# A change to a kernel

A Trainium2 kernel in raw Bass. Each change is traced through the code before it is run; then its result is given, and at the end why.

## The inputs

The reference program's inputs, by name, type and shape:

~~~text
x: float32 [2, 1024, 256]
ctx_1024: float32 [2, 77, 256]
mask_Bx1x1xS2_bf1: bool [2, 1, 1, 77]
mask_BxS2_ik0: int32 [2, 77]
g_xattn: float32 [2]
g_ffn: float32 [2]
L0_xattn_Wq: float32 [256, 256]
L0_xattn_bq: float32 [256]
L0_xattn_Wk: float32 [256, 256]
L0_xattn_bk: float32 [256]
L0_xattn_Wv: float32 [256, 256]
L0_xattn_bv: float32 [256]
L0_xattn_Wo: float32 [256, 256]
L0_xattn_bo: float32 [256]
L0_ffn_sW1: float32 [1, 256, 1024]
L0_ffn_sb1: float32 [1, 1024]
L0_ffn_sW2: float32 [1, 1024, 256]
L0_ffn_sb2: float32 [1, 256]
L0_ffn_rW1: float32 [15, 256, 512]
L0_ffn_rb1: float32 [15, 512]
L0_ffn_rW2: float32 [15, 512, 256]
L0_ffn_rb2: float32 [15, 256]
L0_ffn_gW: float32 [256, 15]
L0_ffn_gb: float32 [15]
L1_xattn_q_w: float32 [256, 256]
L1_xattn_q_b: float32 [256]
L1_xattn_k_w: float32 [256, 256]
L1_xattn_k_b: float32 [256]
L1_xattn_v_w: float32 [256, 256]
L1_xattn_v_b: float32 [256]
L1_ffn_Wg: float32 [256, 8]
L1_ffn_bg: float32 [8]
L1_ffn_W1: float32 [8, 256, 512]
L1_ffn_b1: float32 [8, 512]
L1_ffn_W2: float32 [8, 512, 256]
L1_ffn_b2: float32 [8, 256]
~~~

## The kernel

This version passes the check below. Parts that the changes do not touch are left out, as marked.

~~~python
from contextlib import ExitStack
import numpy as np
import concourse.bass as bass
from concourse import mybir
F32 = mybir.dt.float32
F16 = mybir.dt.float16
BF16 = mybir.dt.bfloat16
I32 = mybir.dt.int32
U8 = mybir.dt.uint8
ACT = mybir.ActivationFunctionType
ALU = mybir.AluOpType
AX_X = mybir.AxisListType.X
P = 128
D = 256
DC = D // P
B = 2
S = 1024
NT = B * S // P
TB = NT // B
KEYS = 77
HEADS = 16
# ... lines 22 to 27 stand in the diff
WPART = WCOLS // 2
BCOLS = HID + D
WSCALE = 16.0
MASKED = -1e30
EPS = 1e-5
LAYERS = [
# ... lines 34 to 39 stand in the diff
MAXE = max(c["experts"] + c["shared"] for c in LAYERS)
SLOT_TILES = max(routed_tiles(n) + c["shared"] * NT for n, c in enumerate(LAYERS))
class Unit:
    def __init__(self, k, c):
# ... lines 44 to 48 left out
    def shifted(self, d):
        return Unit(self.k, self.c + d)
def run_pipeline(eng, step, n_units, lead, lag, pause=None, at_pause=None):
    lo, hi = lag, n_units - lead
    hi = lo + (hi - lo) // 2 * 2
    def peeled(n):
        if n == pause:
            at_pause()
        step(Unit(0, n), lambda d: 0 <= n + d < n_units)
    for n in range(-lead, lo):
        peeled(n)
    cuts = [lo, hi]
    if pause is not None and lo <= pause < hi:
        assert (pause - lo) % 2 == 0
        cuts = [lo, pause, hi]
    for start, end in zip(cuts, cuts[1:]):
        if start == pause:
            at_pause()
        if end > start:
            with eng.Fori(0, (end - start) // 2) as k:
                for c in (start, start + 1):
                    step(Unit(k, c), lambda d: True)
    for n in range(hi, n_units + lag):
        peeled(n)
class Chain:
    def __init__(self, eng, sem, base=0):
        self.eng, self.sem, self.base, self.n = eng, sem, base, 0
    def __call__(self, ins):
        self.n += 1
        ins.then_inc(self.sem, 1)
        self.eng.wait_ge(self.sem, self.base + self.n)
class Build:
# ... lines 81 to 84 left out
    def sem(self, name):
        handle = self.nc.alloc_semaphore(name=name)
        self.sems.append(handle)
        return handle
# ... lines 89 to 93 left out
    def sb(self, name, shape, dt):
        return self.ctx.enter_context(self.nc.sbuf_tensor(name, shape, dt))
    def persistent(self):
        nc, sb = self.nc, self.sb
        self.x = sb("x_all", [P, NT, D], F32)
        self.mv = sb("mean_var", [P, NT, 2], F32)
        self.rstd = sb("rstd", [P, NT], F32)
        self.ident = sb("ident", [P, P], F32)
        self.ones_row = sb("ones_row", [1, P], F32)
        self.ones_bf = sb("ones_bf", [P, P], BF16)
        self.before = sb("before", [P, P], BF16)
        self.ones16 = sb("ones16", [2, P], F16)
# ... lines 106 to 111 stand in the diff
        d = nc.dram_tensor
        self.xg = d("expert_rows_in", (SLOT_TILES * P, D), F32).ap()
        self.yg = d("expert_rows_out", (SLOT_TILES * P, D), F32).ap()
        self.bg = d("expert_biases", (MAXE, 2, BCOLS), F16).ap()
    def start(self):
        nc = self.nc
        with ExitStack() as tmp:
            zeros = tmp.enter_context(nc.sbuf_tensor("zeros", [P, 2 * D], F32))
            stats = tmp.enter_context(nc.sbuf_tensor("stats0", [P, NT, 6], F32))
            s_x, s_g, s_zero, s_fill = self.sem("x_loaded"), self.sem("gates_loaded"), self.sem("zero_ready"), self.sem("slots_filled")
            s_c, s_c2, s_v = self.sem("const_step"), self.sem("const_dve"), self.sem("stats0_step")
# ... lines 123 to 125 left out
            def _(sp):
# ... lines 127 to 132 left out
                with sp.Fori(0, SLOT_TILES // 2) as t:
                    sp.dma_start(self.xg[bass.ds(t * (2 * P), 2 * P), :].rearrange("(a p) d -> p a d", p=P),
# ... lines 135 to 139 left out
            def _(pool):
                step = Chain(pool, s_c)
                nc.gpsimd.memset(zeros[:], 0.0).then_inc(s_zero, 1)
                step(nc.gpsimd.memset(self.ident[:], 0.0))
                step(nc.gpsimd.affine_select(out=self.ident[:], in_=self.ident[:], compare_op=ALU.not_equal, fill=1.0,
                                             base=0, pattern=[[-1, P]], channel_multiplier=1))
                step(nc.gpsimd.memset(self.ones_bf[:], 1.0))
                step(nc.gpsimd.affine_select(out=self.before[:], in_=self.ones_bf[:], compare_op=ALU.is_gt, fill=0.0,
                                             base=0, pattern=[[1, P]], channel_multiplier=-1))
                step(nc.gpsimd.memset(self.head_mask[:], 1.0))
                step(nc.gpsimd.affine_select(out=self.head_mask[:], in_=self.head_mask[:], compare_op=ALU.is_ge,
# ... lines 151 to 156 stand in the diff
                pool.wait_ge(s_v, 2 * NT + 1)
                step(nc.gpsimd.tensor_tensor(self.rstd[:], self.rstd[:], self.half[:], ALU.pow))
            @block.scalar
            def _(act):
# ... lines 161 to 164 left out
            def _(dve):
                dve.wait_ge(s_x, 64)
                for t in range(NT):
                    nc.vector.bn_stats(stats[:, t, :], self.x[:, t, :]).then_inc(s_v, 1)
                dve.wait_ge(s_v, NT)
                for t in range(NT):
                    nc.vector.bn_aggr(self.mv[:, t, :], stats[:, t, :]).then_inc(s_v, 1)
                dve.wait_ge(s_v, 2 * NT)
                nc.vector.tensor_scalar(self.rstd[:], self.mv[:, :, 1], EPS, None, ALU.add).then_inc(s_v, 1)
                dve.wait_ge(s_v, 2 * NT + 1)
    def keep_row(self, dve, ready, ready_at, step, base, x_new, row, stats, mv1, T):
# ... lines 176 to 178 left out
        dve.wait_ge(step, base + 1)
        nc.vector.tensor_scalar(row, x_new[:], 0.0, None, ALU.add)
        nc.vector.bn_aggr(mv1[:], stats[:]).then_inc(step, 1)
        dve.wait_ge(step, base + 2)
        nc.vector.tensor_scalar(self.mv[:, bass.ds(T, 1), :].rearrange("p a d -> p (a d)"), mv1[:], 0.0, None,
                                ALU.add).then_inc(step, 1)
    def store(self):
        s_out = self.sem("out_stored")
# ... lines 187 to 194 left out
    def attention(self, L):
        nc, cfg, ins = self.nc, LAYERS[L], self.ins
        out_proj = cfg["out_proj"]
        n_exp = cfg["experts"] + cfg["shared"]
        pre = f"l{L}_"
        sem = lambda name: self.sem(pre + name)
        with ExitStack() as tmp:
            sb = lambda name, shape, dt: tmp.enter_context(nc.sbuf_tensor(pre + name, shape, dt))
            psb = lambda name, shape: tmp.enter_context(nc.psum_tensor(pre + name, shape, F32))
# ... lines 204 to 212 stand in the diff
                pss = lambda name, shape: setup.enter_context(nc.psum_tensor(pre + name, shape, F32))
# ... lines 214 to 219 stand in the diff
                b_f = sbs("b_f", [MAXE, BCOLS], F32)
# ... lines 221 to 229 stand in the diff
                def _(sp):
                    loads = [(ctx_t, split(ins["ctx_t"])), (wk, split(ins[f"wk{L}"])), (wv, split(ins[f"wv{L}"])),
                             (bk, ins[f"bk{L}"]), (bv, ins[f"bv{L}"]), (m_raw, ins[f"mask{L}"]),
                             (wq, split(ins[f"wq{L}"])), (bq, ins[f"bq{L}"])]
                    if out_proj:
                        loads += [(wo, split(ins["wo0"])), (bo, ins["bo0"])]
                    for dst, src in loads:
                        sp.dma_start(dst[:], src).then_inc(s_ld, 16)
# ... lines 238 to 241 left out
                n_loads = 16 * (10 if out_proj else 8)
                @block.tensor
                def _(pe):
                    pe.wait_ge(s_ld, n_loads)
                    for j in range(DC):
                        for c in range(DC):
                            mm = nc.tensor.matmul(ps_k[:, j, 0:B * KEYS], wk[:, c, j * P:(j + 1) * P], ctx_t[:, c, :],
# ... lines 249 to 259 stand in the diff
                        act.wait_ge(s_k, j + 1)
                        nc.scalar.activation(kt[:, j, :], ps_k[:, j, 0:B * KEYS], ACT.Identity,
                                             bias=bk[:, j:j + 1]).then_inc(s_kt, 1)
                    act.wait_ge(s_b, 16)
                    nc.scalar.mul(b_f[0:n_exp, :], b_f[0:n_exp, :], WSCALE).then_inc(s_bs, 1)
                    act.wait_ge(s_bs, 1)
# ... lines 266 to 274 stand in the diff
                        nc.vector.tensor_scalar(m_f[:], m_raw[:], 0.0, MASKED, ALU.is_gt, ALU.mult).then_inc(s_d, 1)
                    dve.wait_ge(s_d, 2)
                    for b in range(B):
                        row = m_f[:, b * KEYS:(b + 1) * KEYS].unsqueeze(1).broadcast_to([1, HQ, KEYS])
                        nc.vector.tensor_copy(mask_row[:, b], row).then_inc(s_d, 1)
                    dve.wait_ge(s_bs, 2)
                    nc.vector.tensor_tensor(b_s[0:n_exp, 1, :], b_f[0:n_exp, :], b_s[0:n_exp, 0, :],
# ... lines 282 to 289 stand in the diff
                            src = kt[:, j, b * KEYS:(b + 1) * KEYS].unsqueeze(1).broadcast_to([P, 8, KEYS])
                            msk = self.head_mask[:].unsqueeze(2).broadcast_to([P, 8, KEYS])
                            dst = keys_bd[:, b, 2 * j:2 * j + 2].rearrange("p q h k -> p (q h) k")
                            nc.vector.tensor_tensor(dst, src, msk, ALU.mult).then_inc(s_bd, 1)
# ... lines 294 to 319 stand in the diff
            @block.sync
            def _(sp):
                def load(e, has):
                    for m in range(2):
                        sp.wait_ge(s["w_low"], e.n * 2 + m + 1)
                        sp.dma_start(stage[:, m, :], ins[f"weights{L}"][bass.ds(e.n, 1), :, m * WPART:(m + 1) * WPART]
                                     .rearrange("e p n -> p (e n)")).then_inc(s_stage[m], 16)
                run_pipeline(sp, load, n_exp, 0, 0)
            @block.gpsimd
            def _(pool):
                pool.wait_ge(s["rstd_step"], 1)
                nc.gpsimd.tensor_tensor(self.rstd[:], self.rstd[:], self.half[:], ALU.pow).then_inc(s["rstd_step"], 1)
                pool.wait_ge(s["rstd_step"], 2)
# ... lines 333 to 387 stand in the diff
                                             keys_bd[:, a.u, q].rearrange("p h k -> p (h k)"), start=True, stop=False)
# ... lines 389 to 436 stand in the diff
                        dve.wait_ge(s["w_high"], e * 2 + m + 1)
                        high, low = (self.weights[:, bass.ds(e, 1), w, m * WPART:(m + 1) * WPART].rearrange("p a n -> p (a n)") for w in (0, 1))
                        nc.vector.scalar_tensor_tensor(out=low, in0=stage[:, m, :], scalar=WSCALE, in1=high,
                                                       op0=ALU.mult, op1=ALU.subtract).then_inc(s["w_low"], 1)
                def update(c):
# ... lines 442 to 488 stand in the diff
    def route(self, L):
        nc, cfg, ins = self.nc, LAYERS[L], self.ins
        E, K, shared = cfg["experts"], cfg["topk"], cfg["shared"]
        R = routed_tiles(L)
        pre = f"l{L}_"
        sem = lambda name: self.sem(pre + name)
        self.layer_ctx = ExitStack()
        keep = lambda name, shape, dt: self.layer_ctx.enter_context(nc.sbuf_tensor(pre + name, shape, dt))
        self.xn = keep("xn_all", [P, NT, D], F32)
        self.slots = keep("slots", [P, NT, K], I32)
        self.gate = keep("gate", [P, NT, K], F32)
        with ExitStack() as tmp:
            sb = lambda name, shape, dt: tmp.enter_context(nc.sbuf_tensor(pre + name, shape, dt))
            psb = lambda name, shape: tmp.enter_context(nc.psum_tensor(pre + name, shape, F32))
            wg, bg = sb("wg", [P, DC, E], F32), sb("bg_row", [1, E], F32)
            xn, xn_t = sb("r_xn", [P, 2, D], F32), sb("r_xn_t", [P, 2, DC, P], F32)
            logits = sb("logits", [P, NT, E], F32)
            ps_xt, ps_l = psb("r_ps_xt", [P, 2, 512]), psb("r_ps_l", [P, 2, 512])
            s = {n: sem("r_" + n) for n in ("params", "xn_ready", "turned", "xn_t_ready", "logits_done", "logits_kept")}
            s_row = [sem("r_rows_stored0"), sem("r_rows_stored1")]
            with nc.Block() as block:
                @block.sync
                def _(sp):
                    sp.dma_start(wg[:], ins[f"wg{L}"].rearrange("(c p) e -> p c e", p=P)).then_inc(s["params"], 16)
                    sp.dma_start(bg[:], ins[f"bg{L}"]).then_inc(s["params"], 16)
                    if shared:
                        def rows(t, has):
                            sp.wait_ge(s["xn_ready"], t.n + 1)
                            for h in range(shared):
                                sp.dma_start(self.xg[bass.ds((h * NT + t.n) * P, P), :], xn[:, t.u, :]).then_inc(s_row[t.u], 16)
                        for u in range(2):
                            sp.sem_inc(s_row[u], 16 * shared)
                        run_pipeline(sp, rows, NT, 0, 0)
# ... lines 522 to 524 left out
                def _(pe):
                    pe.wait_ge(s["params"], 32)
                    def step(t, has):
                        if has(1):
                            a = t.shifted(1)
                            pe.wait_ge(s["xn_ready"], a.n + 1)
                            for j in range(DC):
                                mm = nc.tensor.transpose(ps_xt[:, a.u, j * P:(j + 1) * P], xn[:, a.u, j * P:(j + 1) * P], self.ident[:])
                            mm.then_inc(s["turned"], 1)
                        if has(0):
                            pe.wait_ge(s["xn_t_ready"], t.n + 1)
                            pe.wait_ge(s["logits_kept"], t.n + 1)
                            for j in range(DC):
                                nc.tensor.matmul(ps_l[:, t.u, 0:E], xn_t[:, t.u, j, :], wg[:, j, :], start=(j == 0), stop=False)
                            nc.tensor.matmul(ps_l[:, t.u, 0:E], self.ones_row[:], bg[:], start=False, stop=True).then_inc(s["logits_done"], 1)
                    run_pipeline(pe, step, NT, 1, 0)
                @block.scalar
                def _(act):
                    def step(t, has):
                        act.wait_ge(s["turned"], t.n + 1)
                        nc.scalar.copy(xn_t[:, t.u].rearrange("p c t -> p (c t)"), ps_xt[:, t.u, 0:D]).then_inc(s["xn_t_ready"], 1)
                    run_pipeline(act, step, NT, 0, 0)
                @block.vector
                def _(dve):
                    dve.sem_inc(s["logits_kept"], 2)
                    def step(t, has):
                        if has(2):
                            a = t.shifted(2)
                            row = self.x[:, bass.ds(a.n, 1), :].rearrange("p a d -> p (a d)")
                            if not (isinstance(t.n, int) and t.n < 0):
                                dve.wait_ge(s["turned"], t.n + 1)
                                if shared:
                                    dve.wait_ge(s_row[t.u], 16 * shared * (t.i + 2))
                            for dst in (xn[:, a.u, :], self.xn[:, bass.ds(a.n, 1), :].rearrange("p a d -> p (a d)")):
                                ins_ = nc.vector.tensor_scalar(dst, row, self.mv[:, bass.ds(a.n, 1), 0], self.rstd[:, bass.ds(a.n, 1)],
                                                               ALU.subtract, ALU.mult)
                            ins_.then_inc(s["xn_ready"], 1)
                        if has(0):
                            dve.wait_ge(s["logits_done"], t.n + 1)
                            nc.vector.tensor_scalar(logits[:, bass.ds(t.n, 1), :].rearrange("p a e -> p (a e)"), ps_l[:, t.u, 0:E],
                                                    0.0, None, ALU.add).then_inc(s["logits_kept"], 1)
# ... lines 566 to 574 left out
            ends, first = sb("ends", [P, E], F32), sb("first_slot", [P, E], F32)
# ... lines 576 to 580 left out
            q = {n: sem("q_" + n) for n in ("shifted", "exp", "mask", "rank", "iota", "step")}
            bc = lambda ap: ap.unsqueeze(2).broadcast_to([P, NT, E])
            with nc.Block() as block:
# ... lines 584 to 591 left out
                def _(act):
                    act.wait_ge(q["shifted"], 1)
                    nc.scalar.activation(prob[:], prob[:], ACT.Exp, scale=cfg["inv_temp"]).then_inc(q["exp"], 1)
                @block.tensor
                def _(pe):
# ... lines 597 to 603 left out
                    for t in range(NT):
                        mm = nc.tensor.matmul(ps_tot[:, 0:E], self.ones_bf[:], mask[:, t, :], start=(t == 0), stop=(t == NT - 1))
                    mm.then_inc(q["rank"], 1)
                @block.vector
                def _(dve):
                    v, step = nc.vector, Chain(dve, q["step"])
                    step(v.tensor_reduce(mx[:], logits[:], AX_X, ALU.max))
                    v.tensor_tensor(prob[:], logits[:], bc(mx[:]), ALU.subtract).then_inc(q["shifted"], 1)
# ... lines 612 to 615 left out
                    for t in range(NT):
                        ins_ = v.max(out=top8[:, t, :], in_=prob[:, t, :])
                    step(ins_)
                    for t in range(NT):
                        ins_ = v.max_index(out=idx8[:, t, :], in_max=top8[:, t, :], in_values=prob[:, t, :])
# ... lines 621 to 623 left out
                    for j in range(K):
                        ins_ = v.tensor_tensor(chosen[:, j], bc(idx_f[:, :, j]), iota_e[:].unsqueeze(1).broadcast_to([P, NT, E]), ALU.is_equal)
                    step(ins_)
                    for j in range(1, K):
                        last = j == K - 1
                        ins_ = v.tensor_tensor(mask[:] if last else pick[:], chosen[:, 0] if j == 1 else pick[:], chosen[:, j], ALU.add)
                        if not last:
                            step(ins_)
                    ins_.then_inc(q["mask"], 1)
# ... lines 633 to 660 left out
    def experts(self, L):
# ... lines 662 to 666 left out
        sem = lambda name: self.sem(pre + name)
        with ExitStack() as tmp:
            sb = lambda name, shape, dt: tmp.enter_context(nc.sbuf_tensor(pre + name, shape, dt))
            psb = lambda name, shape: tmp.enter_context(nc.psum_tensor(pre + name, shape, F32))
# ... lines 671 to 676 left out
            ps_x, ps_h, ps_t, ps_y = psb("ps_x", [P, 2, 512]), psb("ps_h", [P, HID]), psb("ps_t", [P, HID]), psb("ps_y", [P, 2, 512])
# ... lines 678 to 694 left out
                def step(t, has):
                    if has(4):
                        m = t.shifted(4)
                        sp.wait_ge(s["x_turned"], m.n + 1)
                        sp.dma_start(xin[:, m.u, :], self.xg[bass.ds(m.n * P, P), :]).then_inc(s_x[m.u], 16)
                    if has(3):
                        m = t.shifted(3)
                        e = expert(m)
                        sp.wait_ge(s["h_done"], m.n + 1)
                        sp.dma_start(b1[:, m.u, :], self.bg[bass.ds(e, 1), :, 0:HID].rearrange("e r n -> (e r) n")).then_inc(s_b1[m.u], 16)
                    if has(2):
                        m = t.shifted(2)
                        e = expert(m)
                        sp.wait_ge(s["y_done"], m.n + 1)
                        sp.dma_start(b2[:, m.u, :], self.bg[bass.ds(e, 1), :, HID:BCOLS].rearrange("e r n -> (e r) n")).then_inc(s_b2[m.u], 16)
                    if has(0):
                        sp.wait_ge(s["y_ready"], t.n + 3)
                        sp.dma_start(self.yg[bass.ds(t.n * P, P), :], y[:, t.u, :]).then_inc(s_y[t.u], 16)
# ... lines 713 to 717 left out
            def _(pe):
# ... lines 719 to 723 left out
                def step(t, has):
                    if has(0):
                        pe.wait_ge(s["h_ready"], t.n + 1)
                        for c in range(HC):
                            mm = nc.tensor.transpose(ps_t[:, c * P:(c + 1) * P], h[:, t.u, c * P:(c + 1) * P], self.ident[:])
# ... lines 729 to 758 left out
                def step(t, has):
                    if has(0):
                        act.wait_ge(s["h_turned"], t.n + 1)
                        nc.scalar.copy(hh[:, t.u].rearrange("p c t -> p (c t)"), ps_t[:]).then_inc(s["hh_ready"], 1)
                    if has(2):
                        m = t.shifted(2)
                        act.wait_ge(s["x_turned"], m.n + 3)
                        nc.scalar.copy(xh[:, m.u].rearrange("p c t -> p (c t)"), ps_x[:, m.u, 0:D]).then_inc(s["xh_ready"], 1)
                    if has(1):
                        m = t.shifted(1)
                        act.wait_ge(s["h_done"], m.n + 3)
                        nc.scalar.activation(h[:, m.u, :], ps_h[:], ACT.Gelu, scale=1.0 / WSCALE).then_inc(s["h_ready"], 1)
# ... lines 771 to 774 left out
                def step(t, has):
                    if has(0):
                        dve.wait_ge(s["hh_ready"], t.n + 1)
                        nc.vector.tensor_tensor(hl[:, t.u].rearrange("p c t -> p (c t)"), ps_t[:], hh[:, t.u].rearrange("p c t -> p (c t)"),
                                                ALU.subtract).then_inc(s["hl_ready"], 1)
                    if has(2):
                        m = t.shifted(2)
                        dve.wait_ge(s["xh_ready"], m.n + 1)
                        nc.vector.tensor_tensor(xl[:, m.u].rearrange("p c t -> p (c t)"), ps_x[:, m.u, 0:D],
                                                xh[:, m.u].rearrange("p c t -> p (c t)"), ALU.subtract).then_inc(s["xl_ready"], 1)
                    if has(0):
                        dve.wait_ge(s["y_done"], t.n + 3)
                        dve.wait_ge(s_y[t.u], 16 * t.i + 16)
                        nc.vector.tensor_scalar(y[:, t.u, :], ps_y[:, t.u, 0:D], 1.0 / WSCALE, None, ALU.mult).then_inc(s["y_ready"], 1)
# ... lines 789 to 793 left out
        sem = lambda name: self.sem(pre + name)
# ... lines 795 to 812 left out
                nc.gpsimd.tensor_tensor(self.rstd[:], self.rstd[:], self.half[:], ALU.pow).then_inc(s["rstd_step"], 1)
# ... lines 814 to 851 left out
                nc.vector.tensor_scalar(self.rstd[:], self.mv[:, :, 1], EPS, None, ALU.add).then_inc(s["rstd_step"], 1)
# ... lines 853 to 871 left out
    rows = lambda w: np.ascontiguousarray(w)
# ... lines 873 to 911 left out
~~~

## The check

Each version is built for the chip and then run in the instruction-level simulator with its race detector on. The run must end, and the outputs must be finite and agree with the reference within bounds. A version can fail by a data race, a semaphore race, a deadlock, NaN or inf, wrong values, a read of memory that it has not written, or a refusal by the build. The simulator fills memory that was never written with NaN and refuses most reads of bytes that still belong to an earlier tile.

## Change 1, to the kernel above

~~~diff
--- before.py
+++ after.py
@@ -22,6 +22,10 @@
 HD = D // HEADS
 HQ = 4
 NQ = HEADS // HQ
+PROWS = HEADS * KEYS
+PC = -(-PROWS // P)
+VH = 3
+PROUND = 4
 HID = 512
 HC = HID // P
 WCOLS = DC * HID + HC * D
@@ -34,6 +38,12 @@
     dict(experts=15, topk=3, shared=2, inv_temp=1.0, renorm=False, out_proj=True),
     dict(experts=8, topk=2, shared=0, inv_temp=1.0 / 5.0, renorm=True, out_proj=False),
 ]
+def chunk_rows(c):
+    return min(P, PROWS - c * P)
+def chunk_heads(c):
+    first, last = c * P // KEYS, (c * P + chunk_rows(c) - 1) // KEYS
+    assert last - first < VH
+    return first, last - first + 1
 def routed_tiles(layer):
     c = LAYERS[layer]
     return (c["topk"] * NT * P + c["experts"] * (P - 1)) // P
@@ -106,6 +116,8 @@
         self.gates_in = sb("gates_in", [P, 4], F32)
         self.tg = sb("tanh_gates", [P, 4], F32)
         self.head_mask = sb("head_mask", [P, 8], F32)
+        self.row_head = sb("row_head", [P, PC, VH], F32)
+        self.zeros16 = sb("zeros16", [1, D + HEADS], F16)
         self.half = sb("neg_half", [P, NT], F32)
         self.weights = sb("weights", [P, MAXE, 2, WCOLS], F16)
         self.eid = sb("expert_of_tile", [1, SLOT_TILES], I32)
@@ -151,6 +163,18 @@
                                              fill=0.0, base=0, pattern=[[-HD, 8]], channel_multiplier=1))
                 step(nc.gpsimd.affine_select(out=self.head_mask[:], in_=self.head_mask[:], compare_op=ALU.is_ge,
                                              fill=0.0, base=HD - 1, pattern=[[HD, 8]], channel_multiplier=-1))
+                step(nc.gpsimd.memset(self.row_head[:], 1.0))
+                for c in range(PC):
+                    off = c * P - KEYS * chunk_heads(c)[0]
+                    ins_ = nc.gpsimd.affine_select(out=self.row_head[:, c], in_=self.row_head[:, c], compare_op=ALU.is_ge, fill=0.0,
+                                                   base=off, pattern=[[-KEYS, VH]], channel_multiplier=1)
+                step(ins_)
+                for c in range(PC):
+                    off = c * P - KEYS * chunk_heads(c)[0]
+                    ins_ = nc.gpsimd.affine_select(out=self.row_head[:, c], in_=self.row_head[:, c], compare_op=ALU.is_ge, fill=0.0,
+                                                   base=KEYS - 1 - off, pattern=[[KEYS, VH]], channel_multiplier=-1)
+                step(ins_)
+                step(nc.gpsimd.memset(self.zeros16[:], 0.0))
                 step(nc.gpsimd.memset(self.half[:], -0.5))
                 step(nc.gpsimd.memset(self.ones_row[:], 1.0))
                 step(nc.gpsimd.memset(self.ones16[:], 1.0))
@@ -204,9 +228,9 @@
             wq = sb("wq", [P, DC, D], F32)
             wo = sb("wo", [P, DC, D], F32) if out_proj else None
             bq, bk = sb("bq", [P, DC], F32), sb("bk", [P, DC], F32)
-            bo = sb("bo", [1, D], F32) if out_proj else None
+            bo16 = sb("bo16", [1, 2, D], F16) if out_proj else None
             keys_bd = sb("keys_bd", [P, B, NQ, HQ, KEYS], F32)
-            vals = sb("vals", [KEYS, B, HEADS, HD + 1], F32)
+            vals = sb("vals", [P, B, PC, VH, HD + 1], F32)
             mask_row = sb("mask_row", [1, B, HQ, KEYS], BF16)
             with ExitStack() as setup:
                 sbs = lambda name, shape, dt: setup.enter_context(nc.sbuf_tensor(pre + name, shape, dt))
@@ -214,6 +238,8 @@
                 ctx_t = sbs("ctx_t", [P, DC, B * KEYS], F32)
                 wk, wv = sbs("wk", [P, DC, D], F32), sbs("wv", [P, DC, D], F32)
                 bv = sbs("bv", [1, D], F32)
+                bo = sbs("bo", [1, D], F32) if out_proj else None
+                ctx_rows = sbs("ctx_rows", [P, DC, HEADS, KEYS], F32)
                 m_raw = sbs("m_raw", [1, B * KEYS], U8 if L == 0 else I32)
                 m_f = sbs("m_f", [1, B * KEYS], F32)
                 kt = sbs("kt", [P, DC, B * KEYS], F32)
@@ -221,9 +247,10 @@
                 b_s = sbs("b_s", [MAXE, 2, BCOLS], F16)
                 ps_k = pss("ps_k", [P, DC, 512])
                 ps_v = pss("ps_v", [P, B, 512])
+                v_cols = [ps_v[:, b, 0:PC * VH * HD].rearrange("p (c j d) -> p c j d", c=PC, j=VH) for b in range(B)]
                 s_ld, s_k, s_v, s_kt, s_d, s_b = (sem(x) for x in ("params_loaded", "k_done", "v_done", "kt_done", "setup_step", "biases_loaded"))
                 s_bs, s_bst = sem("bias_split"), sem("biases_stored")
-                s_vals, s_bd = sem("vals_ready"), sem("keys_ready")
+                s_vals, s_bd, s_rows = sem("vals_ready"), sem("keys_ready"), sem("ctx_rows_ready")
                 block = setup.enter_context(nc.Block())
                 split = lambda ap: ap.rearrange("(c p) n -> p c n", p=P)
                 @block.sync
@@ -249,11 +276,15 @@
                                                   start=(c == 0), stop=(c == DC - 1))
                         mm.then_inc(s_k, 1)
                     for b in range(B):
-                        for c in range(DC):
-                            nc.tensor.matmul(ps_v[0:KEYS, b, 0:D], ctx_t[:, c, b * KEYS:(b + 1) * KEYS], wv[:, c, :],
-                                             start=(c == 0), stop=False)
-                        nc.tensor.matmul(ps_v[0:KEYS, b, 0:D], self.ones_row[:, 0:KEYS], bv[:],
-                                         start=False, stop=True).then_inc(s_v, 1)
+                        pe.wait_ge(s_rows, DC * (b + 1))
+                        for k in range(PC):
+                            rows, (h0, nh) = chunk_rows(k), chunk_heads(k)
+                            out = v_cols[b][0:rows, k, 0:nh].rearrange("p j d -> p (j d)")
+                            for c in range(DC):
+                                lhs = ctx_rows[:, c].rearrange("p h k -> p (h k)")[:, k * P:k * P + rows]
+                                nc.tensor.matmul(out, lhs, wv[:, c, h0 * HD:(h0 + nh) * HD], start=(c == 0), stop=False)
+                            mm = nc.tensor.matmul(out, self.ones_row[:, 0:rows], bv[:, h0 * HD:(h0 + nh) * HD], start=False, stop=True)
+                        mm.then_inc(s_v, 1)
                 @block.scalar
                 def _(act):
                     for j in range(DC):
@@ -266,9 +297,15 @@
                     nc.scalar.copy(b_s[0:n_exp, 0, :], b_f[0:n_exp, :]).then_inc(s_bs, 1)
                 @block.vector
                 def _(dve):
-                    nc.vector.memset(vals[:], 1.0).then_inc(s_d, 1)
+                    nc.vector.memset(vals[:], 0.0).then_inc(s_d, 1)
                     dve.wait_ge(s_d, 1)
                     dve.wait_ge(s_ld, n_loads)
+                    for b in range(B):
+                        if b:
+                            dve.wait_ge(s_v, b)
+                        for c in range(DC):
+                            src = ctx_t[:, c, b * KEYS:(b + 1) * KEYS].unsqueeze(1).broadcast_to([P, HEADS, KEYS])
+                            nc.vector.tensor_copy(ctx_rows[:, c], src).then_inc(s_rows, 1)
                     if L == 0:
                         nc.vector.tensor_scalar(m_f[:], m_raw[:], 0.0, MASKED, ALU.is_equal, ALU.mult).then_inc(s_d, 1)
                     else:
@@ -282,8 +319,15 @@
                                             ALU.subtract).then_inc(s_bs, 1)
                     dve.wait_ge(s_v, B)
                     for b in range(B):
-                        nc.vector.tensor_copy(vals[:, b, :, 0:HD],
-                                              ps_v[0:KEYS, b, 0:D].rearrange("k (h d) -> k h d", h=HEADS)).then_inc(s_vals, 1)
+                        for k in range(PC):
+                            rows, (h0, nh) = chunk_rows(k), chunk_heads(k)
+                            own = self.row_head[0:rows, k, 0:nh].unsqueeze(2).broadcast_to([rows, nh, HD])
+                            nc.vector.tensor_tensor(vals[0:rows, b, k, 0:nh, 0:HD], v_cols[b][0:rows, k, 0:nh], own, ALU.mult)
+                        nc.vector.tensor_copy(vals[:, b, :, :, HD], self.row_head[:]).then_inc(s_vals, 1)
+                    if out_proj:
+                        nc.vector.tensor_copy(bo16[:, 0], bo[:]).then_inc(s_d, 1)
+                        dve.wait_ge(s_d, 3 + B)
+                        nc.vector.tensor_tensor(bo16[:, 1], bo[:], bo16[:, 0], ALU.subtract).then_inc(s_d, 1)
                     dve.wait_ge(s_kt, DC)
                     for b in range(B):
                         for j in range(DC):
@@ -294,26 +338,27 @@
             xn, xn_t, q_t = sb("xn", [P, 2, D], F32), sb("xn_t", [P, 2, DC, P], F32), sb("q_t", [P, 2, DC, P], F32)
             probs = sb("probs", [P, 2, HEADS, KEYS], F32)
             smax = sb("smax", [P, 2, NQ, HQ], F32)
-            probs_t = sb("probs_t", [KEYS, NQ, HQ, P], F32)
+            probs_t = sb("probs_t", [P, PC, P], F32)
             rec, att = sb("rec", [P, HEADS, 1], F32), sb("att", [P, HEADS, HD], F32)
             att_t = sb("att_t", [P, DC, P], F32)
             stats, mv1, x_new = sb("stats", [P, 6], F32), sb("mv1", [P, 2], F32), sb("x_new", [P, D], F32)
             stage = sb("stage", [P, 2, WPART], F32)
             ps_s = psb("ps_s", [P, NQ, 512])
-            ps_t = psb("ps_t", [P, 2, 512])
-            ps_a = psb("ps_a", [P, 512])
-            ps_o = psb("ps_o", [P, 512])
-            ps_xt = ps_a[:, 0:D]
-            ps_q = ps_a[:, D:2 * D]
-            ps_av = ps_o[:, 0:HEADS * (HD + 1)].rearrange("p (h e) -> p h e", h=HEADS)
+            ps_tq, ps_tx, ps_ta, ps_o_bank = (psb(x, [P, 512]) for x in ("ps_tq", "ps_tx", "ps_ta", "ps_o"))
+            scores = ps_s[:, :, 0:HQ * KEYS].rearrange("p q (h k) -> p q h k", h=HQ)
+            ps_q, ps_xt, ps_o = ps_tq[:, 0:D], ps_tx[:, 0:D], ps_o_bank[:, 0:D]
+            ps_av = ps_ta[:, 0:HEADS * (HD + 1)].rearrange("p (h e) -> p h e", h=HEADS)
+            rounds = [range(r, min(r + PROUND, PC)) for r in range(0, PC, PROUND)]
+            turned_at = [ps[:].rearrange("p (c t) -> p c t", c=PROUND) for ps in (ps_tq, ps_tx, ps_ta)]
+            NR = len(rounds)
             names = ("xn_ready", "xt_done", "xn_t_ready", "q_done", "q_t_ready", "scores_done", "smax_step", "shifted",
-                     "probs_ready", "turned", "pt_ready_act", "pt_ready_dve", "av_done", "att_step", "att_turned",
-                     "att_t_ready", "proj_done", "x_updated", "stats_step", "ps_a_free",
-                     "w_high", "w_low", "rstd_step")
+                     "probs_ready", "turned", "pt_ready", "av_done", "att_step", "att_turned",
+                     "att_t_ready", "proj_done", "x_updated", "stats_step", "w_high", "w_low", "rstd_step")
             s = {n: sem(n) for n in names}
             s_stage = [sem("w_staged0"), sem("w_staged1")]
             block = tmp.enter_context(nc.Block())
             tile_of = lambda un: un.i + TB * un.u
+            LEAD, LAG = 3, 2
             per_unit = 2 * n_exp // NT
             assert per_unit in (1, 2)
             pieces = lambda un: [(un.n, 0), (un.n, 1)] if per_unit == 2 else [(un.i, un.u)]
@@ -333,55 +378,10 @@
             @block.tensor
             def _(pe):
                 def step(un, has):
-                    ahead, here, behind = has(2), has(0), has(-1)
-                    n, a, c = un.n, un.shifted(2), un.shifted(-1)
-                    if behind and out_proj:
-                        pe.wait_ge(s["att_step"], 2 * c.n + 2)
-                        for j in range(DC):
-                            mm = nc.tensor.transpose(ps_o[:, j * P:(j + 1) * P],
-                                                     att[:].rearrange("p h d -> p (h d)")[:, j * P:(j + 1) * P], self.ident[:])
-                        mm.then_inc(s["att_turned"], 1)
-                    if here:
-                        pe.wait_ge(s["probs_ready"], n + 1)
-                        for r in range(2):
-                            pe.wait_ge(s["pt_ready_act" if r == 0 else "pt_ready_dve"], 2 * n + 1)
-                            for h in range(HQ):
-                                mm = nc.tensor.transpose(ps_t[0:KEYS, r, h * P:(h + 1) * P], probs[:, un.u, HQ * r + h, :], self.ident[:])
-                            mm.then_inc(s["turned"], 1)
-                    if ahead:
-                        pe.wait_ge(s["xn_ready"], a.n + 1)
-                        pe.wait_ge(s["q_t_ready"], 2 * a.n + 1)
-                        for j in range(DC):
-                            mm = nc.tensor.transpose(ps_xt[:, j * P:(j + 1) * P], xn[:, a.u, j * P:(j + 1) * P], self.ident[:])
-                        mm.then_inc(s["xt_done"], 1)
-                    if behind and out_proj:
-                        pe.wait_ge(s["att_t_ready"], c.n + 1)
-                        for j in range(DC):
-                            nc.tensor.matmul(ps_o[:, 0:D], att_t[:, j, :], wo[:, j, :], start=(j == 0), stop=False)
-                        nc.tensor.matmul(ps_o[:, 0:D], self.ones_row[:], bo[:], start=False, stop=True).then_inc(s["proj_done"], 1)
-                    if here:
-                        for r in range(2, 4):
-                            pe.wait_ge(s["pt_ready_act" if r == 2 else "pt_ready_dve"], 2 * n + 2)
-                            for h in range(HQ):
-                                mm = nc.tensor.transpose(ps_t[0:KEYS, r - 2, h * P:(h + 1) * P], probs[:, un.u, HQ * r + h, :], self.ident[:])
-                            mm.then_inc(s["turned"], 1)
-                    if ahead:
-                        pe.wait_ge(s["xn_t_ready"], a.n + 1)
-                        for j in range(DC):
-                            for c_ in range(DC):
-                                mm = nc.tensor.matmul(ps_q[:, j * P:(j + 1) * P], wq[:, c_, j * P:(j + 1) * P], xn_t[:, a.u, c_, :],
-                                                      start=(c_ == 0), stop=(c_ == DC - 1))
-                        mm.then_inc(s["q_done"], 1)
-                    if here:
-                        pe.wait_ge(s["x_updated"], n + 1)
-                        for r in range(NQ):
-                            pe.wait_ge(s["pt_ready_act" if r % 2 == 0 else "pt_ready_dve"], 2 * n + 2 + r // 2)
-                            for h in range(HQ):
-                                mm = nc.tensor.matmul(ps_av[:, HQ * r + h, :], probs_t[:, r, h, :], vals[:, un.u, HQ * r + h, :],
-                                                      start=True, stop=True)
-                            mm.then_inc(s["av_done"], 1)
-                    if ahead:
-                        pe.wait_ge(s["q_t_ready"], 2 * a.n + 3)
+                    n = un.n
+                    if has(1):
+                        a = un.shifted(1)
+                        pe.wait_ge(s["q_t_ready"], DC * a.n + DC)
                         pe.wait_ge(s["shifted"], a.n + 1)
                         for q in range(NQ):
                             nc.tensor.matmul(ps_s[:, q, 0:HQ * KEYS], q_t[:, a.u, q // 2, :],
@@ -389,48 +389,105 @@
                             mm = nc.tensor.matmul(ps_s[:, q, 0:HQ * KEYS], self.ones_bf[0:1, :],
                                                   mask_row[:, a.u].rearrange("p h k -> p (h k)"), start=False, stop=True)
                         mm.then_inc(s["scores_done"], 1)
-                run_pipeline(pe, step, NT, 2, 1)
+                    if has(0):
+                        pe.wait_ge(s["probs_ready"], n + 1)
+                        rows_of = probs[:, un.u].rearrange("p h k -> p (h k)")
+                        for r, chunks in enumerate(rounds):
+                            if r == 1 and has(2):
+                                pe.wait_ge(s["xn_t_ready"], n + 3)
+                            if r == 2:
+                                pe.wait_ge(s["att_step"], 2 * n + 2)
+                            for i, c in enumerate(chunks):
+                                mm = nc.tensor.transpose(turned_at[r][0:chunk_rows(c), i, :], rows_of[:, c * P:c * P + chunk_rows(c)], self.ident[:])
+                            mm.then_inc(s["turned"], 1)
+                    if has(-1) and out_proj:
+                        c = un.shifted(-1)
+                        pe.wait_ge(s["att_step"], 2 * n + 2)
+                        pe.wait_ge(s["x_updated"], n)
+                        for j in range(DC):
+                            mm = nc.tensor.transpose(ps_o[:, j * P:(j + 1) * P],
+                                                     att[:].rearrange("p h d -> p (h d)")[:, j * P:(j + 1) * P], self.ident[:])
+                        mm.then_inc(s["att_turned"], 1)
+                    if has(2):
+                        a = un.shifted(2)
+                        pe.wait_ge(s["xn_t_ready"], a.n + 1)
+                        if has(0):
+                            pe.wait_ge(s["pt_ready"], NR * n + 1)
+                        for j in range(DC):
+                            for c in range(DC):
+                                mm = nc.tensor.matmul(ps_q[:, j * P:(j + 1) * P], wq[:, c, j * P:(j + 1) * P], xn_t[:, a.u, c, :],
+                                                      start=(c == 0), stop=(c == DC - 1))
+                        mm.then_inc(s["q_done"], 1)
+                    if has(3):
+                        a = un.shifted(3)
+                        pe.wait_ge(s["xn_ready"], a.n + 1)
+                        if has(0):
+                            pe.wait_ge(s["pt_ready"], NR * n + 2)
+                        elif has(2):
+                            pe.wait_ge(s["xn_t_ready"], n + 3)
+                        for j in range(DC):
+                            mm = nc.tensor.transpose(ps_xt[:, j * P:(j + 1) * P], xn[:, a.u, j * P:(j + 1) * P], self.ident[:])
+                        mm.then_inc(s["xt_done"], 1)
+                    if has(-1) and out_proj:
+                        pe.wait_ge(s["att_t_ready"], n)
+                        for j in range(DC):
+                            nc.tensor.matmul(ps_o, att_t[:, j, :], wo[:, j, :], start=(j == 0), stop=False)
+                        nc.tensor.matmul(ps_o, self.ones16[0:1, :], bo16[:, 0], start=False, stop=False)
+                        nc.tensor.matmul(ps_o, self.ones16[0:1, :], bo16[:, 1], start=False, stop=True).then_inc(s["proj_done"], 1)
+                    if has(0):
+                        pe.wait_ge(s["pt_ready"], NR * n + NR)
+                        nc.tensor.matmul(ps_ta[:, 0:HEADS * (HD + 1)], self.zeros16[:, 0:P], self.zeros16[:], start=True, stop=True)
+                        for c in range(PC):
+                            h0, nh = chunk_heads(c)
+                            mm = nc.tensor.matmul(ps_av[:, h0:h0 + nh, :].rearrange("p h e -> p (h e)"), probs_t[0:chunk_rows(c), c, :],
+                                                  vals[0:chunk_rows(c), un.u, c, 0:nh, :].rearrange("p j e -> p (j e)"),
+                                                  start=False, stop=True, skip_group_check=True)
+                        mm.then_inc(s["av_done"], 1)
+                run_pipeline(pe, step, NT, LEAD, LAG)
             @block.scalar
             def _(act):
-                act.sem_inc(s["q_t_ready"], 1)
-                act.sem_inc(s["pt_ready_act"], 1)
                 def weight_high(pieces):
                     for e, m in pieces:
                         act.wait_ge(s_stage[m], 16 * e + 16)
                         nc.scalar.activation(self.weights[:, bass.ds(e, 1), 0, m * WPART:(m + 1) * WPART].rearrange("p a n -> p (a n)"),
                                              stage[:, m, :], ACT.Copy, scale=WSCALE).then_inc(s["w_high"], 1)
                 def step(un, has):
-                    ahead, here, behind = has(2), has(0), has(-1)
-                    n, a, c = un.n, un.shifted(2), un.shifted(-1)
-                    if behind and out_proj:
-                        act.wait_ge(s["att_turned"], c.n + 1)
-                        nc.scalar.copy(att_t[:].rearrange("p c t -> p (c t)"), ps_o[:, 0:D]).then_inc(s["att_t_ready"], 1)
-                    if here:
-                        act.wait_ge(s["turned"], 4 * n + 1)
-                        nc.scalar.copy(probs_t[:, 0].rearrange("k h t -> k (h t)"), ps_t[0:KEYS, 0, :]).then_inc(s["pt_ready_act"], 1)
-                    if ahead:
-                        act.wait_ge(s["xt_done"], a.n + 1)
-                        nc.scalar.copy(xn_t[:, a.u].rearrange("p c t -> p (c t)"), ps_xt).then_inc(s["xn_t_ready"], 1)
-                    if here:
-                        act.wait_ge(s["turned"], 4 * n + 3)
-                        nc.scalar.copy(probs_t[:, 2].rearrange("k h t -> k (h t)"), ps_t[0:KEYS, 0, :]).then_inc(s["pt_ready_act"], 1)
-                    if ahead:
+                    n = un.n
+                    if has(0):
+                        act.wait_ge(s["shifted"], n + 2)
+                        rows_of = probs[:, un.u].rearrange("p h k -> p (h k)")
+                        nc.scalar.activation(rows_of, rows_of, ACT.Exp, scale=float(HD) ** -0.5).then_inc(s["probs_ready"], 1)
+                        weight_high(pieces(un)[:1])
+                        for r, chunks in enumerate(rounds):
+                            act.wait_ge(s["turned"], NR * n + r + 1)
+                            if chunk_rows(chunks[-1]) < P:
+                                nc.scalar.copy(probs_t[:, chunks[0]:chunks[-1], :], turned_at[r][:, 0:len(chunks) - 1, :])
+                                rows = chunk_rows(chunks[-1])
+                                nc.scalar.copy(probs_t[0:rows, chunks[-1], :], turned_at[r][0:rows, len(chunks) - 1, :]).then_inc(s["pt_ready"], 1)
+                            else:
+                                nc.scalar.copy(probs_t[:, chunks[0]:chunks[-1] + 1, :], turned_at[r][:, 0:len(chunks), :]).then_inc(s["pt_ready"], 1)
+                    if has(-1) and out_proj:
+                        act.wait_ge(s["att_turned"], n)
+                        nc.scalar.copy(att_t[:].rearrange("p c t -> p (c t)"), ps_o).then_inc(s["att_t_ready"], 1)
+                    if has(2):
+                        a = un.shifted(2)
                         act.wait_ge(s["q_done"], a.n + 1)
                         for j in range(DC):
                             nc.scalar.activation(q_t[:, a.u, j, :], ps_q[:, j * P:(j + 1) * P], ACT.Identity,
                                                  bias=bq[:, j:j + 1]).then_inc(s["q_t_ready"], 1)
-                        act.wait_ge(s["shifted"], a.n + 2)
-                        nc.scalar.activation(probs[:, a.u].rearrange("p h k -> p (h k)"), probs[:, a.u].rearrange("p h k -> p (h k)"),
-                                             ACT.Exp, scale=float(HD) ** -0.5).then_inc(s["probs_ready"], 1)
-                    if here:
-                        weight_high(pieces(un))
-                run_pipeline(act, step, NT, 2, 1)
+                    if has(3):
+                        a = un.shifted(3)
+                        act.wait_ge(s["xt_done"], a.n + 1)
+                        nc.scalar.copy(xn_t[:, a.u].rearrange("p c t -> p (c t)"), ps_xt).then_inc(s["xn_t_ready"], 1)
+                    if has(0):
+                        weight_high(pieces(un)[1:])
+                run_pipeline(act, step, NT, LEAD, LAG)
                 weight_high([(e, m) for e in range(per_unit * NT // 2, n_exp) for m in range(2)])
             @block.vector
             def _(dve):
                 dve.sem_inc(s["x_updated"], 1)
                 dve.sem_inc(s["shifted"], 1)
-                dve.sem_inc(s["pt_ready_dve"], 1)
+                dve.sem_inc(s["att_step"], 2)
                 dve.sem_inc(s["w_low"], 2)
                 def weight_low(pieces):
                     for e, m in pieces:
@@ -442,47 +499,42 @@
                     row = self.x[:, bass.ds(tile_of(c), 1), :].rearrange("p a d -> p (a d)")
                     if out_proj:
                         dve.wait_ge(s["proj_done"], c.n + 1)
-                    branch = ps_o[:, 0:D] if out_proj else att[:].rearrange("p h d -> p (h d)")
+                    branch = ps_o if out_proj else att[:].rearrange("p h d -> p (h d)")
                     nc.vector.scalar_tensor_tensor(out=x_new[:], in0=branch, scalar=self.tg[:, 2 * L:2 * L + 1],
                                                    in1=row, op0=ALU.mult, op1=ALU.add).then_inc(s["x_updated"], 1)
                     self.keep_row(dve, s["x_updated"], c.n + 2, s["stats_step"], 3 * c.n, x_new, row, stats, mv1, tile_of(c))
                 def step(un, has):
-                    ahead, here, behind = has(2), has(0), has(-1)
-                    n, a, c = un.n, un.shifted(2), un.shifted(-1)
-                    if ahead:
-                        T = tile_of(a)
-                        if not (isinstance(n, int) and n < 0):
-                            dve.wait_ge(s["xt_done"], n + 1)
-                        nc.vector.tensor_scalar(xn[:, a.u, :], self.x[:, bass.ds(T, 1), :].rearrange("p a d -> p (a d)"),
-                                                self.mv[:, bass.ds(T, 1), 0], self.rstd[:, bass.ds(T, 1)],
-                                                ALU.subtract, ALU.mult).then_inc(s["xn_ready"], 1)
-                    if here:
-                        dve.wait_ge(s["turned"], 4 * n + 2)
-                        nc.vector.tensor_copy(probs_t[:, 1].rearrange("k h t -> k (h t)"), ps_t[0:KEYS, 1, :]).then_inc(s["pt_ready_dve"], 1)
-                    if behind and out_proj:
-                        update(c)
-                    if here:
-                        dve.wait_ge(s["turned"], 4 * n + 4)
-                        nc.vector.tensor_copy(probs_t[:, 3].rearrange("k h t -> k (h t)"), ps_t[0:KEYS, 1, :]).then_inc(s["pt_ready_dve"], 1)
-                        dve.wait_ge(s["av_done"], 4 * n + 4)
+                    n = un.n
+                    if has(-2) and out_proj:
+                        update(un.shifted(-2))
+                    if has(-1):
+                        dve.wait_ge(s["av_done"], n)
                         nc.vector.reciprocal(rec[:], ps_av[:, :, HD:HD + 1]).then_inc(s["att_step"], 1)
                         dve.wait_ge(s["att_step"], 2 * n + 1)
                         nc.vector.tensor_tensor(att[:], ps_av[:, :, 0:HD], rec[:].broadcast_to([P, HEADS, HD]),
                                                 ALU.mult).then_inc(s["att_step"], 1)
                         if not out_proj:
                             dve.wait_ge(s["att_step"], 2 * n + 2)
-                            update(un)
-                    if ahead:
+                            update(un.shifted(-1))
+                    if has(3):
+                        a = un.shifted(3)
+                        T = tile_of(a)
+                        if not (isinstance(n, int) and n < -1):
+                            dve.wait_ge(s["xt_done"], n + 2)
+                        nc.vector.tensor_scalar(xn[:, a.u, :], self.x[:, bass.ds(T, 1), :].rearrange("p a d -> p (a d)"),
+                                                self.mv[:, bass.ds(T, 1), 0], self.rstd[:, bass.ds(T, 1)],
+                                                ALU.subtract, ALU.mult).then_inc(s["xn_ready"], 1)
+                    if has(1):
+                        a = un.shifted(1)
                         dve.wait_ge(s["scores_done"], a.n + 1)
-                        sc = ps_s[:, :, 0:HQ * KEYS].rearrange("p q (h k) -> p q h k", h=HQ)
-                        nc.vector.tensor_reduce(smax[:, a.u], sc, AX_X, ALU.max).then_inc(s["smax_step"], 1)
+                        nc.vector.tensor_reduce(smax[:, a.u], scores, AX_X, ALU.max).then_inc(s["smax_step"], 1)
                         dve.wait_ge(s["smax_step"], a.n + 1)
-                        nc.vector.tensor_tensor(probs[:, a.u].rearrange("p (q h) k -> p q h k", q=NQ), sc,
+                        nc.vector.tensor_tensor(probs[:, a.u].rearrange("p (q h) k -> p q h k", q=NQ), scores,
                                                 smax[:, a.u].unsqueeze(3).broadcast_to([P, NQ, HQ, KEYS]),
                                                 ALU.subtract).then_inc(s["shifted"], 1)
-                    if here:
+                    if has(0):
                         weight_low(pieces(un))
-                run_pipeline(dve, step, NT, 2, 1)
+                run_pipeline(dve, step, NT, LEAD, LAG)
                 weight_low([(e, m) for e in range(per_unit * NT // 2, n_exp) for m in range(2)])
                 dve.wait_ge(s["stats_step"], 3 * NT)
                 nc.vector.tensor_scalar(self.rstd[:], self.mv[:, :, 1], EPS, None, ALU.add).then_inc(s["rstd_step"], 1)
~~~

### Trace

1. Hunks in order.
 - Constants: PROWS 1232, PC 10, VH 3, PROUND 4.
 - `chunk_rows` and `chunk_heads`.
 - Persistent `row_head` and `zeros16`.
 - Pool fills in `start`.
 - Shapes: `bo16` replaces the lasting `bo`, and `vals` becomes [P,2,10,3,17].
 - Setup tensors: `bo`, `ctx_rows`, view `v_cols`, semaphore `s_rows`.
 - PE setup: V is computed per chunk.
 - DVE setup: `ctx_rows`, masked `vals`, split `bo16`.
 - Main buffers: `probs_t` [P,10,128]; banks `ps_tq`, `ps_tx`, `ps_ta`, `ps_o`; semaphores `pt_ready`, `att_step`; LEAD 3, LAG 2.
 - PE, ACT and DVE steps are reordered.

2. Chunks. 9*128=1152, so chunk 9 has 80 rows. The (first, count) pairs are (0,2),(1,3),(3,2),(4,3),(6,3),(8,2),(9,3),(11,3),(13,2),(14,2). No count exceeds 3 and the last head is 15. The assert holds.

3. `row_head`. The first select keeps `off + p - 77j >= 0` and the second keeps `76 - off + 77j - p >= 0`, which is membership in head h0+j. For chunk 9, off=74: j=0 keeps p 0..2 and j=1 keeps p 3..79. j=2 is one from p=80 but is never read. Does `step(ins_)` on only the last of ten selects cover the others? Each Q7 core finishes its share of one instruction before the next, and completion needs all eight, so the last completion covers the ten. Each select touches its own columns. `zeros16` has 272 columns = 16*17.

4. Space. The main phase changes by vals +1904, probs_t -3072, row_head +120, zeros16 +544 and bo16 against bo 0: net -504 bytes. In setup, persistent tensors are about 158800, lasting attention tensors 20304 and setup tensors about 25400, so about 204500 of about 212800. That leaves about 8 KiB. PSUM in main is 4+4 = 8 banks.

5. Setup V. DVE copies `ctx_rows` for b=0 (s_rows 2), waits `s_v` 1, then copies b=1 (s_rows 4). PE waits 2, then 4. The b=1 overwrite comes after the last b=0 matmul, and matmuls complete in order. No cycle, since PE's b=0 needs only s_rows 2. `v_cols` uses 480 of 512 columns. `start=True` for a later chunk clears bits of finished groups only. Row r of chunk k is ctx[key] times the weights of heads h0.., and bias is added. Shapes are [rows, nh*16].

6. `vals`. The memset is waited by `s_d` 1. Products fill columns 0:16 and the copy fills column 16 with the head mask, so the softmax denominator sums the right 77 rows. One operand is PSUM, one SBUF, which is legal for VectorE. For `bo16`, `s_d` counts memset 1, m_f 2, mask rows 4, high half 5; `3 + B` = 5 matches. `bo` is still among the ten loads.

7. Pipeline trips. lead 3 and lag 2 give peeled n=-3..1, a loop over 2..11, and peeled 12..17. In the loop n-2>=0 and n+3<=14, so constant True is right.

8. Bank `ps_tq`. Could round 0 of tile n overwrite q of tile n+1 before ACT reads it? The scores part waits `q_t_ready` >= 2(n+2), which is both halves of tile n+1. For n=15 that was met at step 14. q of tile n+2 waits `pt_ready` >= 3n+1, ACT's round 0 copy. In the prologue at n=-1, q of tile 1 follows the wait `q_t_ready` >= 2. The removed initial increment agrees with these counts.

9. Bank `ps_tx`. Round 1 at n waits `xn_t_ready` >= n+3, tile n+2's copy. xt of n+3 waits `pt_ready` >= 3n+2. At n=-2 and -1 the `elif` waits 1 and 2. For n=14 the last xt (tile 15) was covered by step 13's wait for 16.

10. Bank `ps_ta`. Round 2 waits `att_step` >= 2n+2: initial 2 plus two per finished tile, so DVE has read tile n-1's averages. n=0 needs 2, supplied. The zero matmul waits `pt_ready` >= 3n+3. It sets bits over 272 columns and clears the rest. The ten `start=False` matmuls then add, including heads shared by two chunks. Operand rows 0:80 for chunk 9 match what ACT wrote.

11. Bank `ps_o`. att transposes wait `x_updated` >= n: initial 1 plus n-1 updates, hence tile n-2's read done; n=1 is met by the initial 1. Projection waits `att_t_ready` >= n, after ACT's read. fp16 bias rows join the fp32 group with K=1 and start partition 0.

12. SBUF reuse.
 - `probs_t` for tile n is written after `turned` 3n+1, behind the averages of n-1 in PE order.
 - `probs[u]` for n+1 is written after `scores_done` n+2, behind the transposes of n-1.
 - `xn[u]` for n+3 waits `xt_done` n+2. n=-1 waits 1; n=-3,-2 need none.
 - `xn_t[u]` for n+3 follows xt n+3, behind q of n+1.
 - `q_t[u]` for n+2 follows q_done, behind the scores of n.
 - `att` for n-1 follows `av_done` n, issued after the transposes of n-2.
 - `att_t` for n-1 follows `att_turned` n, behind the projection of n-2.

13. Is there a wait cycle at a middle step n=5? PE scores need ACT and DVE step 4. DVE update of 3 needs proj_done 4 and averages of 4 need av_done 5, both from PE step 4. ACT exp needs shifted 7 from DVE step 4. PE rounds, ACT copies, PE att transposes, q, xt and projection then alternate in the same order on both engines. ACT's first weight piece needs stage 0 of e=5, so `w_low` >= 11, reached by DVE's first piece in step 4. That piece needs `w_high` 9, and the second needs `w_high` 10 from the end of ACT step 4, which needs no DVE step 5. No cycle.

14. Last trips. n=16: `att_step` 34, `x_updated` 16 and `av_done` 16 are reachable. n=17 updates tile 15 on `proj_done` 16. Without projection, `update` runs at has(-1) right after `att_step` 2n+2; its `x_updated` wait c.n+2 equals 1+(c+1). stats_step reaches 48. Weight pieces: layer 0 leaves e=16, layer 1 none.

15. Is the float view used with legal slices? The copy `turned_at[2][:, 0:1, :]` and the 80-row copy read only written parts. `skip_group_check=True` is a builder argument; the Trainium skill does not say how it is taken, and nothing printed contradicts it.

16. Weighing. No failing place emerged. The riskiest access is the shared accumulation in `ps_ta`, closed by the `zeros16` matmul behind `pt_ready` 3n+3 and `att_step` 2n+2. The remaining doubt is builder checks on the mixed accumulation. The forecast is that the version passes.

Verdict before the run: it passes the check (chance of passing: 84 in 100).

### Result

The version passed the check.

## Why change 1 passed

A near version failed with a data race:

~~~text
PsumBankConflict: PSUM bank conflict (core 0): PE WRITE(l0_ps_s) and the earlier Activation READ(l0_ps_s) both use PSUM bank 2, partitions 0-31, and nothing orders them: the earlier instruction is Activation instruction #9 and engine PE is only synchronized with Activation instructions through #8.
Prior Instruction I-886 : ACT TensorCopy wait:S[l0_xt_done]>=2 out=[dt.float32@l0_xn_t_set+256:[[512, 128], [1, 256]]] in=[dt.float32@l0_ps_s_set+1332:[[2048, 128], [512, 2], [1, 128]]]  update:S[l0_xn_t_ready]++1
[cut]
~~~

From that version to this one (the hunks that bear on the fault; 3 others are left out):

~~~diff
--- before.py
+++ after.py
@@ -345,15 +345,10 @@
             stage = sb("stage", [P, 2, WPART], F32)
             ps_s = psb("ps_s", [P, NQ, 512])
-            ps_t = psb("ps_t", [P, 2, 512])
-            ps_av_bank = psb("ps_av", [P, 512])
-            ps_qo = psb("ps_qo", [P, 512])
+            ps_tq, ps_tx, ps_ta, ps_o_bank = (psb(x, [P, 512]) for x in ("ps_tq", "ps_tx", "ps_ta", "ps_o"))
             scores = ps_s[:, :, 0:HQ * KEYS].rearrange("p q (h k) -> p q h k", h=HQ)
-            spare = ps_s[:, :, HQ * KEYS:HQ * KEYS + P]
-            ps_xt = spare[:, 2:4]
-            ps_q, ps_o = ps_qo[:, 0:D], ps_qo[:, D:2 * D]
-            ps_av = ps_av_bank[:, 0:HEADS * (HD + 1)].rearrange("p (h e) -> p h e", h=HEADS)
-            full = PC // PROUND
-            rounds = [range(r * PROUND, min((r + 1) * PROUND, PC)) for r in range(full + 1)]
-            turned_at = [ps_t[:, r].rearrange("p (c t) -> p c t", c=PROUND) for r in range(full)] + [spare[:, 0:2]]
+            ps_q, ps_xt, ps_o = ps_tq[:, 0:D], ps_tx[:, 0:D], ps_o_bank[:, 0:D]
+            ps_av = ps_ta[:, 0:HEADS * (HD + 1)].rearrange("p (h e) -> p h e", h=HEADS)
+            rounds = [range(r, min(r + PROUND, PC)) for r in range(0, PC, PROUND)]
+            turned_at = [ps[:].rearrange("p (c t) -> p c t", c=PROUND) for ps in (ps_tq, ps_tx, ps_ta)]
             NR = len(rounds)
             names = ("xn_ready", "xt_done", "xn_t_ready", "q_done", "q_t_ready", "scores_done", "smax_step", "shifted",
@@ -399,4 +394,8 @@
                         rows_of = probs[:, un.u].rearrange("p h k -> p (h k)")
                         for r, chunks in enumerate(rounds):
+                            if r == 1 and has(2):
+                                pe.wait_ge(s["xn_t_ready"], n + 3)
+                            if r == 2:
+                                pe.wait_ge(s["att_step"], 2 * n + 2)
                             for i, c in enumerate(chunks):
                                 mm = nc.tensor.transpose(turned_at[r][0:chunk_rows(c), i, :], rows_of[:, c * P:c * P + chunk_rows(c)], self.ident[:])
@@ -421,6 +422,10 @@
                         a = un.shifted(3)
                         pe.wait_ge(s["xn_ready"], a.n + 1)
+                        if has(0):
+                            pe.wait_ge(s["pt_ready"], NR * n + 2)
+                        elif has(2):
+                            pe.wait_ge(s["xn_t_ready"], n + 3)
                         for j in range(DC):
-                            mm = nc.tensor.transpose(ps_xt[:, j, :], xn[:, a.u, j * P:(j + 1) * P], self.ident[:])
+                            mm = nc.tensor.transpose(ps_xt[:, j * P:(j + 1) * P], xn[:, a.u, j * P:(j + 1) * P], self.ident[:])
                         mm.then_inc(s["xt_done"], 1)
                     if has(-1) and out_proj:
@@ -476,5 +479,5 @@
                         a = un.shifted(3)
                         act.wait_ge(s["xt_done"], a.n + 1)
-                        nc.scalar.copy(xn_t[:, a.u], ps_xt).then_inc(s["xn_t_ready"], 1)
+                        nc.scalar.copy(xn_t[:, a.u].rearrange("p c t -> p (c t)"), ps_xt).then_inc(s["xn_t_ready"], 1)
                     if has(0):
                         weight_high(pieces(un)[1:])
~~~

The likeliest break is a bank that ScalarE still reads when PE writes it. In the near version `ps_xt = spare[:, 2:4]` lay in score banks 2 and 3. The ACT instruction in the message waits `l0_xt_done` >= 2, so it is the copy of tile 1's turned rows at n=-2, and its offset 1332 = 2*512 + 308 is bank 2's spare columns. In ACT order it follows the `q_t` activations of tile 0. PE's scores of tile 0 at n=-1 wait only `q_t_ready` >= 2 and `shifted` >= 1, which reach those activations but not the copy. The PE write is likely the first score matmul of bank 2, as the message gives no id. Disjoint columns do not help: the rule, from the message and the PSUM skill page, goes by bank and 32-partition quadrant.

Here `ps_xt` is in its own bank `ps_tx`, and only DVE reads `ps_s`, before `shifted` rises. Sharing `ps_tx` with round 1 is kept right by three waits: `xn_t_ready` >= n + 3 before round 1, `pt_ready` >= 3n + 2 before the next turn of x, and in the prologue `xn_t_ready` >= n + 3 (1 at n=-2, 2 at n=-1). The pass was in the simulator; a chip run is not run.

The trace in hindsight. The forecast was right. Step 9 decided it: it traced both users of bank `ps_tx` through prologue, middle and last trips, and its counts hold on recount; steps 8, 10 and 11, with step 14 for the last trips, do the same for the other three banks. Step 3 is false in "j=2 is one from p=80 but is never read": `nc.vector.tensor_copy(vals[:, b, :, :, HD], self.row_head[:])` reads all of `row_head`; only the copied result is left unused, since the matmuls take `0:nh` and 80 rows. No step closed the score banks, where the near version failed; their guard is `shifted` >= a.n + 1. The result settles step 15's doubt over `skip_group_check=True`: the build accepted it.

To carry over. When PSUM views are packed into spare columns or banks are shared between stages, list every engine that touches each bank and check that each PE write waits for the last read by another engine of any column there, prologue trips included.
